# Re-timing the routing of the paired sorted jobs and the first group's base count across the vector, tensor and gpsimd streams of the attention phase

A Trainium2 kernel in raw Bass, reviewed for correctness before it was run.

## The reference

~~~python
import numpy as np
import jax
import jax.numpy as jnp
def _softmax(x, axis=-1):
    return jax.nn.softmax(x, axis=axis)
def _gelu(x):
    return jax.nn.gelu(x, approximate=True)
def _silu(x):
    return jax.nn.silu(x)
def _sigmoid(x):
    return jax.nn.sigmoid(x)
def _layernorm(x, axis=-1, eps=1e-05):
    m = jnp.mean(x, axis=axis, keepdims=True)
    v = jnp.var(x, axis=axis, keepdims=True)
    return (x - m) / jnp.sqrt(v + eps)
def _scatter_add(tgt, idx, src, axis=0):
    return tgt.at[idx].add(src)
def _segment_sum(src, seg, n):
    return jax.ops.segment_sum(src, seg, n)
kernel_name = 'mk_macaron_d1_jaxref_r8_a9ba8a'
def setup_inputs(seed: int=0):
    np.random.seed(seed)
    _w = jnp.asarray
    def _L0_attn_setup():
        import jax, jax.numpy as jnp
        import numpy as np
        NUM_HEADS = 16
        key = jax.random.key(seed)
        x = jax.random.normal(key, (4, 256, 128), dtype=jnp.float32)
        return {'x': x}
    _L0_attn_in = _L0_attn_setup()
    def _L0_ffn_setup():
        import jax, jax.numpy as jnp
        import numpy as np
        D_MODEL = 128
        NUM_EXPERTS = 8
        TOP_K = 2
        B, S = (4, 256)
        key = jax.random.key(seed)
        ks = jax.random.split(key, 7)
        scale_in = 1.0 / np.sqrt(D_MODEL)
        scale_hid = 1.0 / np.sqrt(2 * D_MODEL)
        return {'x': jax.random.normal(ks[0], (B, S, D_MODEL), dtype=jnp.float32), 'Wg': jax.random.normal(ks[1], (D_MODEL, NUM_EXPERTS), dtype=jnp.float32) * scale_in, 'bg': jnp.zeros((NUM_EXPERTS,), dtype=jnp.float32), 'W1': jax.random.normal(ks[2], (NUM_EXPERTS, D_MODEL, 2 * D_MODEL), dtype=jnp.float32) * scale_in, 'b1': jnp.zeros((NUM_EXPERTS, 2 * D_MODEL), dtype=jnp.float32), 'W2': jax.random.normal(ks[3], (NUM_EXPERTS, 2 * D_MODEL, D_MODEL), dtype=jnp.float32) * scale_hid, 'b2': jnp.zeros((NUM_EXPERTS, D_MODEL), dtype=jnp.float32)}
    _L0_ffn_in = _L0_ffn_setup()
    _d = {'L0_attn_x': _L0_attn_in['x'], 'L0_ffn_Wg': _L0_ffn_in['Wg'], 'L0_ffn_bg': _L0_ffn_in['bg'], 'L0_ffn_W1': _L0_ffn_in['W1'], 'L0_ffn_b1': _L0_ffn_in['b1'], 'L0_ffn_W2': _L0_ffn_in['W2'], 'L0_ffn_b2': _L0_ffn_in['b2']}
    _x0 = _d['L0_attn_x']
    _d['L0_attn_x'] = jax.random.normal(jax.random.fold_in(jax.random.key(seed), 1), (16, 512, 128), dtype=_x0.dtype)
    del _x0
    return _d
def reference(L0_attn_x, L0_ffn_Wg, L0_ffn_bg, L0_ffn_W1, L0_ffn_b1, L0_ffn_W2, L0_ffn_b2):
    def _L0_attn_ref(x):
        import jax, jax.numpy as jnp
        import numpy as np
        NUM_HEADS = 16
        B, T, D = x.shape
        H = NUM_HEADS
        hd = D // H
        xh = x.reshape(B, T, H, hd)
        x_centered = xh - jnp.mean(xh, axis=1, keepdims=True)
        corr = jnp.einsum('bthd,bThd->bhtT', x_centered, x_centered)
        corr = jax.nn.softmax(corr, axis=-1)
        out = jnp.einsum('bhtT,bThd->bthd', corr, xh)
        return out.reshape(B, T, D)
    def _L0_ffn_ref(x, Wg, bg, W1, b1, W2, b2):
        import jax, jax.numpy as jnp
        import numpy as np
        D_MODEL = 128
        NUM_EXPERTS = 8
        TOP_K = 2
        B, S = (4, 256)
        Bb, Ss, D = x.shape
        E = Wg.shape[1]
        xf = x.reshape(-1, D)
        logits = xf @ Wg + bg
        probs = jax.nn.softmax(logits, axis=-1)
        w, idx = jax.lax.top_k(probs, TOP_K)
        w = w / jnp.sum(w, axis=-1, keepdims=True)
        comb = jnp.sum(jax.nn.one_hot(idx, E, dtype=xf.dtype) * w[..., None], axis=1)
        h = jax.nn.relu(jnp.einsum('nd,edh->enh', xf, W1) + b1[:, None, :])
        y = jnp.einsum('enh,ehd->end', h, W2) + b2[:, None, :]
        out = jnp.einsum('end,ne->nd', y, comb)
        return out.reshape(Bb, Ss, D)
    x = L0_attn_x
    x = x + 0.5 * _L0_ffn_ref(_layernorm(x, axis=-1), L0_ffn_Wg, L0_ffn_bg, L0_ffn_W1, L0_ffn_b1, L0_ffn_W2, L0_ffn_b2)
    x = x + _L0_attn_ref(_layernorm(x, axis=-1))
    x = x + 0.5 * _L0_ffn_ref(_layernorm(x, axis=-1), L0_ffn_Wg, L0_ffn_bg, L0_ffn_W1, L0_ffn_b1, L0_ffn_W2, L0_ffn_b2)
    return x
_drawn_inputs = setup_inputs
def setup_inputs(seed=0):
    import zlib
    import numpy as np
    out = dict(_drawn_inputs(seed))
    spreads = {'L0_ffn_bg': (0.0, 0.1), 'L0_ffn_b1': (0.0, 0.1), 'L0_ffn_b2': (0.0, 0.1)}
    factors = {}
    for name, (base, spread) in spreads.items():
        noise = np.random.default_rng([zlib.crc32(name.encode()), seed]).standard_normal(out[name].shape)
        drawn = base * np.exp(spread * noise) if base else spread * noise
        out[name] = jnp.asarray(drawn.astype(out[name].dtype))
    for name, factor in factors.items():
        out[name] = (out[name] * factor).astype(out[name].dtype)
    return out
~~~

## The kernel before

This version passed the check below.

Parts that the change does not touch are left out, as marked.

~~~python
from contextlib import ExitStack
import concourse.bass as bass
import numpy as np
from concourse import mybir
P = 128
S, T, D = 16, 512, 128
J = T // P
E, F = 8, 256
C = F // P
TOPK = 2
AHEAD = 2
SMALL = 4
CHUNKS = 4
PAIR = E // CHUNKS
H, HD = 16, 8
Q = 4
G = H // Q
W = P // Q
UNITS = J * 2
RING = 6
SIDES = 2
EPS = 1e-5
CENTRED = float(T)
SCORE = 1.0 / CENTRED ** 2
UNIT = 4096.0
SHIFT = 50.0
NJOBS = 10, 12
EXTRA = 3
STEPPED = 5
MOST = max(NJOBS)
GROUP = 0, NJOBS[0], sum(NJOBS)
WHOLE = S - NJOBS[0]
JOBS = WHOLE + S - NJOBS[1]
PLACES = {"f_": JOBS - WHOLE, "a_": 2, "r_": 4}
SORTED = sum(NJOBS)
TILES = 2 * MOST + E - 1
TILE0 = 0, 2 * NJOBS[0] + E - 1, 2 * SORTED + 2 * (E - 1)
REGION = MOST * T + T
ROWS = E * REGION
SLOTS = MOST * TOPK * J
XNS = 5
LOW = -3.0e38
EARLY = WHOLE - 2
RUSH = WHOLE - 3, 13
TILED = WHOLE - 2
PAUSES = G * (RUSH[0] + 1), G * (RUSH[1] + 1)
PACE = 2, 4, 7, 8, 10, 12, 13, 16, 17, 20, 22, 24, 26, 27, 30, 32
LAST_PACE = 2, 3, 5, 6, 8, 9, 11, 12, 14, 15, 17, 18, 20, 21, 23, 24
COLLECTED = {14: (1, 1, 1, 1, 1, 1, 1, 2) * 2, 15: (1, 1, 1, 1, 1, 1, 1, 2) * 2}
COMBINED = {(14, 2): 0, (15, 0): 1, (15, 2): 2, (15, 3): 3}
COLLECTS = [(2, 2, 2, 2, 2, 2, 2, 2)] * 3 + [(2, 2, 2, 2, 2, 2, 0, 0)]
ADDED = {(0, 3): 8, (0, 4): 9, (0, 7): 10, (1, 0): 11, (1, 3): 12, (1, 4): 13, (1, 7): 14, (2, 0): 15,
         (2, 3): 16, (2, 4): 17, (2, 7): 18, (3, 0): 19, (3, 3): 20, (3, 4): 21}
ADDS = 1, 3, 4, 5
LAST_ADDS = 1, 3, 4, 5, 6, 7
F32, F16, I32 = mybir.dt.float32, mybir.dt.float16, mybir.dt.int32
F32R = mybir.dt.float32r
ALU = mybir.AluOpType
ACT = mybir.ActivationFunctionType
AX = mybir.AxisListType
IDENT, TIES = 0, P
MINUS_HALF, EPSILON, MINUS_ONE = TIES + E * E, TIES + E * E + 1, TIES + E * E + 2
BELOW = TIES + E * E + 3
IDENT16 = BELOW + P // 2
BACKWARD = IDENT16 + P // 2
UPTO = BACKWARD + E
START = UPTO + E * E
STEPS = START + E
INDEX = STEPS + MOST
INDEXED = INDEX + TILES
NCONST = INDEXED + TILES
# ... lines 72 to 108 left out
def job_at(s):
    return s - TILED + GROUP[1] + EXTRA if TILED <= s < RUSH[1] else None
def two_at(s):
    return (EARLY + 2 * s, EARLY + 2 * s + 1) if 0 <= s < RUSH[0] else None
def extra_at(i, step):
    x, odd = divmod(i - 1 - step, STEPPED)
    return GROUP[1] + x if odd == 0 and 0 <= x < EXTRA else None
def route_place(q):
    return q % PLACES["r_"]
def gate_row_place(n):
    return 1 if n == WHOLE else side(n)
# ... lines 120 to 123 left out
def early_at(n):
    return {early_base(q): q for q in range(EARLY)}.get(n)
def rows_slot(q):
    return 2 + q % 3 if q < EARLY else (q - EARLY) % XNS
def before_in_slot(q):
    return max([k for k in range(q) if rows_slot(k) == rows_slot(q)], default=None)
def third(m):
    return m % 3 if m < WHOLE * E else (m - WHOLE * E) % 3
def build(nc, x_in, wg_in, bg_in, w1_rows, b1_in, w2_rows, b2_in, const_in, gates_dram, sorted_rows, tile_rows, out):
    with ExitStack() as ctx:
        def sb(name, shape, dt=F32):
            return ctx.enter_context(nc.sbuf_tensor(name, shape, dt))
        def sem(name):
            return ctx.enter_context(nc.semaphore(name))
        def sems(name, n):
            return [sem(f"{name}_{k}") for k in range(n)]
        X = sb("X", [P, S * J * D])
        weights = sb("weights", [P, E, 4, F], F32R)
        WG = sb("WG", [P, W])
        WG_last = sb("WG_last", [P, E])
        b2T = sb("b2T", [P, E])
        K = sb("K", [P, NCONST])
# ... lines 146 to 155 left out
        moments, vare, rstd = [{a: sb(a + name, [P, PLACES[a]] + shape) for a in PLACES} for name, shape in (
            ("moments", [J, 2]), ("vare", [J]), ("rstd", [J]))]
        less, offset = [{a: sb(a + name, [P, PLACES[a], J]) for a in ("f_", "r_")} for name in ("less", "offset")]
        xn = sb("xn", [P, XNS, J, D])
        xnf = xn[:, 0:2, :, :]
# ... lines 161 to 179 left out
        rest = sb("rest", [P, J, E])
        after = sb("after", [P, J])
        diff = sb("diff", [P, J])
        pick = sb("pick", [P, 2, TOPK, J, E])
# ... lines 184 to 239 left out
        ps = ctx.enter_context(nc.psum_tensor("ps", [P, 8, T], F32))
        PREP, TURN = 6, 7
        MIX, MISC = 6, 7
        TILE_BACK = 6
# ... lines 244 to 277 left out
 r_counted r_pos r_placed r_slot r_exp r_weighed r_gate_one r_gates
 g_base g_zrowf g_zrow g_total g_count g_placed g_row g_home g_expert
 t_turned t_xh t_xl t_weights t_hidden t_high t_low t_expert t_y t_back t_out
 c_half c_added
 a_stats a_mean a_rstd a_xn a_value a_summed a_means a_cent a_square a_cleared a_high a_low a_norms a_rows
 a_turned a_operands a_scores a_probs a_mixed a_copied a_back a_recip a_normed a_added""".split()
# ... lines 284 to 458 left out
        def each(column):
            return const(column).to_broadcast([P, J])
        def norm_pool(pool, a, n, u):
            pool.wait_ge(sm[a + "mean"], n + 1)
            nc.gpsimd.tensor_tensor(vare[a][:, u, :], moments[a][:, u, :, 1], each(EPSILON), ALU.add).then_inc(sm[a + "vare"], 1)
# ... lines 464 to 575 left out
        def early_vector(dve, n, e):
            if e == 2 and early_at(n) is not None:
                route_stats(dve, early_at(n))
            if early_at(n - 1) is not None:
                if e in (2, 4, 5):
# ... lines 581 to 586 left out
        def early_scalar(act, n, e):
            if e == 5 and early_at(n) is not None:
                q = early_at(n)
                other = before_in_slot(q)
                if other is not None:
                    act.wait_ge(sent[other % XNS], 16 * TOPK * J * (other // XNS + 1))
                norm_rows_scaled(act, "r_", sorted_seq(q), q, route_place(q), q % 2,
                                 lambda rows, u, j: (xn[:, rows_slot(q), j, 0:D - 1], rows[:, 0:D - 1]), [])
            if e == 7 and early_at(n) is not None:
# ... lines 596 to 606 left out
        def early_gpsimd(pool, n, e):
            if e == 3 and early_at(n) is not None:
                norm_pool(pool, "r_", early_at(n), route_place(early_at(n)))
            if n < WHOLE - 1 and early_at(n - 2) is not None and e >= 4:
                send(pool, early_at(n - 2), e - 4)
# ... lines 612 to 616 left out
        def ffn_tensor(pe, first, last):
# ... lines 618 to 633 left out
            for n in range(first, last):
                for e in range(E):
# ... lines 636 to 645 left out
                    if m == WHOLE * E - 3:
                        pe.wait_ge(sm["a_cent"], 1)
                        pe.wait_ge(sm["r_pos"], EARLY)
                        attn_turn(pe, 0)
                    if m == WHOLE * E:
# ... lines 651 to 776 left out
        def ffn_vector(dve, first, last):
# ... lines 778 to 824 left out
            for n in range(first, last):
                for e in range(E):
# ... lines 827 to 841 left out
                        ffn_ranking(dve, 1)
                    if m == WHOLE * E:
                        ffn_low_rows(dve, WHOLE + 1)
                    if m == WHOLE * E + 2:
                        ffn_ranking(dve, WHOLE + 1)
                    if e == (4 if n == 0 else 3 if n == WHOLE else 1) and n < last - 1:
                        ffn_gating(dve, n + 1)
                    if e == 3 and n > first:
                        ffn_add(dve, n - 1)
                    if n < last - 2:
                        if e == 0 and n < WHOLE:
                            ffn_stats(dve, n + 2)
                        if e == 0 and n == WHOLE + 1:
                            ffn_stats(dve, n + 2)
                        if e == 6 and n >= WHOLE:
                            ffn_low_rows(dve, n + 2)
                        if e == 7:
                            ffn_ranking(dve, n + 2)
                    if n == WHOLE - 2:
                        if e == 0:
                            norm_stats(dve, "a_", 0, 0, 0)
                        if e == 3:
                            attn_norm_rows(dve, 0)
                        if e == 6:
                            attn_sum(dve, 0)
                    if n == WHOLE - 1:
                        if e == 0:
                            attn_centre(dve, 0)
                        if e == 2:
                            attn_low_rows(dve, 0)
                        if e == 3:
                            attn_shift(dve, 0)
                        if e == 7:
                            route_stats(dve, EARLY)
                            route_stats(dve, EARLY + 1)
                    if n < WHOLE:
                        early_vector(dve, n, e)
                    if (n - WHOLE, e) in ADDED:
                        at = ADDED[n - WHOLE, e]
                        add_half(dve, GROUP[1] + at // TOPK, at % TOPK)
            if last < JOBS:
                scale(last * E - 1)
            else:
                total_up(last * E - 2)
                u, e = side(JOBS - 1), E - 1
                dve.wait_ge(sm["f_expert"], JOBS * E)
                for h in range(2):
                    at = slice(h * T // 2, (h + 1) * T // 2)
                    nc.vector.scalar_tensor_tensor(part[:, e % 2, at], ps[:, output_bank(JOBS * E - 1), at], b2T[:, e:e + 1],
                                                   gates_on_all[u][:, e, at], ALU.add, ALU.mult).then_inc(sm["f_scaled"], 1)
                dve.wait_ge(sm["f_summed"], JOBS * (E - 1) - 1)
                for h in range(2):
                    at = slice(h * T // 2, (h + 1) * T // 2)
                    dve.wait_ge(sm["f_scaled"], JOBS * E + h)
                    nc.vector.tensor_tensor(acc[:, u, at], acc[:, u, at], part[:, e % 2, at], ALU.add).then_inc(sm["f_summed"], 1)
        def ffn_copy_rows(act, n):
            act.wait_ge(sm["f_turned"], n + 1)
            reached(act, sm["f_logits"], n)
            if early_at(n - 3) is not None:
                act.wait_ge(sm["r_logits"], early_at(n - 3) + 1)
            if n == WHOLE:
                act.wait_ge(sm["r_logits"], SORTED)
            nc.scalar.activation(xnT[:, :], ps[:, rows_bank(n), :], ACT.Copy).then_inc(sm["f_xnT"], 1)
        def ffn_copy_high(act, n):
            if n == WHOLE:
                act.wait_ge(sm["f_again"], 1)
                act.wait_ge(sm["t_hidden"], (TILE0[2] - 1) * C)
            elif n == WHOLE + 1:
                act.wait_ge(sm["t_hidden"], TILE0[2] * C)
# ... lines 911 to 1008 left out
        def ffn_gpsimd(pool, first, last):
# ... lines 1010 to 1014 left out
            if first == 0:
                norm_pool(pool, "f_", 0, place(0))
                second_half_of_w2(pool, 0)
                pool.wait_ge(sm["w1_shifted"], 2)
                shift_w1(pool, nc.gpsimd, 2)
                second_half_of_w2(pool, 1)
                shift_w1(pool, nc.gpsimd, 3)
                norm_pool(pool, "f_", 1, place(1))
                second_half_of_w2(pool, 2)
                second_half_of_w2(pool, 3)
            for n in range(first, last):
                for e in range(E):
# ... lines 1027 to 1031 left out
                    if (n < WHOLE - 2 or n == WHOLE + 1) and e == 1:
                        norm_pool(pool, "f_", n + 2, place(n + 2))
                    if n >= WHOLE:
                        c = sum(sum(s) for s in COLLECTED.values()) + sum(sum(job) for job in COLLECTS[:n - WHOLE]) + sum(COLLECTS[n - WHOLE][:e])
# ... lines 1036 to 1039 left out
                    if n == WHOLE - 2 and e == 1:
                        norm_pool(pool, "a_", 0, 0)
                    if n == WHOLE - 1 and e == 1:
                        attn_square_rows(pool, 0)
                    if n == WHOLE - 1 and e == 2:
                        attn_values(pool, 0)
            if last < JOBS:
                total_up(last * E - 1)
        def route_stats(dve, q):
            if q < GROUP[1]:
                dve.wait_ge(x_loaded(sorted_seq(q)), 16)
            else:
                dve.wait_ge(sm["a_added"], (sorted_seq(q) + 1) * G // SIDES)
            norm_stats(dve, "r_", sorted_seq(q), q, route_place(q))
        def route_rows(dve, q):
            other = before_in_slot(q)
            if other is not None:
                dve.wait_ge(sent[other % XNS], 16 * TOPK * J * (other // XNS + 1))
            norm_rows(dve, "r_", sorted_seq(q), q, route_place(q), q % 2, lambda rows, u, j: (xn[:, rows_slot(q), j, 0:D - 1], rows[:, 0:D - 1]),
                      [("f_turned", WHOLE)] if q >= EARLY else [])
        def route_turn(pe, q):
            pe.wait_ge(sm["r_xn"], q + 1)
            for j in range(J):
                ins = nc.tensor.transpose(ps[:, PREP if q < EARLY else MISC, j * P:(j + 1) * P], xn[:, rows_slot(q), j, :], ident)
            ins.then_inc(sm["r_turned"], 1)
        def route_logits(pe, q):
# ... lines 1066 to 1069 left out
        def route_counts(pe, q):
# ... lines 1071 to 1078 left out
            ins.then_inc(sm["r_counted"], 1)
        def group_base(pe, y):
            last = GROUP[y + 1] - 1
            pe.wait_ge(sm["r_run"], last)
# ... lines 1083 to 1141 left out
        def route_copy_rows(dve, q):
# ... lines 1143 to 1145 left out
            nc.vector.tensor_copy(xnT[:, :], ps[:, MISC, :]).then_inc(sm["r_xnT"], 1)
        def route_copy_logits(dve, q):
            dve.wait_ge(sm["r_logits"], q + 1)
            nc.vector.tensor_copy(rlg[:, :, :], logits_ps).then_inc(sm["r_lg"], 1)
        def route_rank(dve, q, parts=range(3)):
# ... lines 1151 to 1162 left out
            if 1 in parts:
# ... lines 1164 to 1167 left out
                dve.wait_ge(sm["r_ranked"], 11 * q + 6)
                nc.vector.tensor_reduce(after[:, :], rest[:, :, :], AX.X, ALU.max).then_inc(sm["r_ranked"], 1)
                dve.wait_ge(sm["r_ranked"], 11 * q + 7)
                nc.vector.tensor_tensor(diff[:, :], after[:, :], rtop[:, :], ALU.subtract).then_inc(sm["r_diff"], 1)
                nc.vector.tensor_tensor(alike[:, :, :], rest[:, :, :], column(after), ALU.is_equal).then_inc(sm["r_ranked"], 1)
            if 2 in parts:
                dve.wait_ge(sm["r_ranked"], 11 * q + 8)
# ... lines 1175 to 1207 left out
        def group_start(dve, y):
            reached(dve, sm["g_total"], y)
            nc.vector.memset(taken[:, GROUP[y] % 2, 0, :], 0.0).then_inc(sm["r_cleared"], 1)
        def group_tails(dve, y):
            dve.wait_ge(sm["g_base"], y + 1)
            nc.vector.tensor_tensor(zrowf[:, :], count_ps, K[:, START:START + E], ALU.add).then_inc(sm["g_zrowf"], 1)
            dve.wait_ge(sm["g_zrowf"], y + 1)
            nc.vector.tensor_copy(zrow[:, y, :], zrowf[:, :]).then_inc(sm["g_zrow"], 1)
        def group_counts(dve, y):
# ... lines 1217 to 1442 left out
        def attn_tensor(pe, a, b):
            for g in range(a, b):
                s, hg = g // G, g % G
                job, earlier, two, two_earlier = job_at(s), job_at(s - 1), two_at(s), two_at(s - 1)
                for k in range(UNITS):
                    n = g * UNITS + k
# ... lines 1449 to 1455 left out
                        ffn_back(pe, WHOLE - 1)
                    if k == (4 if g == 0 else 0) and g + 1 < S * G:
                        if g == 0:
                            pe.wait_ge(sm["f_added"], WHOLE)
                        reached(pe, sm["a_normed"], (g - 1) // SIDES)
                        if hg == 0 and earlier is not None:
                            pe.wait_ge(sm["r_pos"], earlier + 1)
                        if hg == 0 and two_earlier is not None:
                            pe.wait_ge(sm["r_pos"], two_earlier[1] + 1)
                        if g == PAUSES[0]:
                            pe.wait_ge(sm["r_pos"], GROUP[1] + EXTRA)
                        if g == PAUSES[1]:
                            pe.wait_ge(sm["f_xl"], WHOLE + 1)
                        if hg == 1 and two is not None:
                            pe.wait_ge(sm["r_xnT"], two[0] + 1)
                        if hg == 2 and two is not None:
                            pe.wait_ge(sm["r_xnT"], two[1] + 1)
                        elif hg == 2 and job is not None:
                            pe.wait_ge(sm["r_xnT"], job + 1)
                        elif hg == 2 and s + 1 < S:
                            pe.wait_ge(sm["a_cent"], s + 2)
                        attn_turn(pe, g + 1)
                    if k == 2 and hg == 0 and s == RUSH[1] - 1:
                        pe.wait_ge(sm["a_operands"], g + 2)
                        group_base(pe, 1)
                    if k == 2 and hg == 0 and s in RUSH:
                        pe.wait_ge(sm["a_operands"], g + 2)
                        group_total(pe, RUSH.index(s))
                    if k == 2 and hg == 1 and two is not None:
                        pe.wait_ge(sm["a_operands"], g + 2)
                        route_logits(pe, two[0])
                    if k == 2 and hg == 2 and (two is not None or job is not None):
                        pe.wait_ge(sm["a_operands"], g + 2)
                        route_logits(pe, job if two is None else two[1])
                    if k == 2 and hg == 3 and two is not None:
                        pe.wait_ge(sm["a_operands"], g + 2)
                        route_counts(pe, two[0])
                        if s == RUSH[0] - 1:
                            group_base(pe, 0)
                    if k == 4 and g % SIDES == 0 and g > a:
                        if hg == 2 and (two is not None or job is not None):
                            pe.wait_ge(sm["r_lg"], (job if two is None else two[1]) + 1)
                        if g + 1 < S * G:
                            pe.wait_ge(sm["a_operands"], g + 2)
                        if hg == 0 and s == RUSH[1] - 1:
                            pe.wait_ge(sm["g_zrowf"], 2)
                        if hg == 0 and s in RUSH:
                            pe.wait_ge(sm["g_count"], RUSH.index(s) + 1)
                        attn_back(pe, g // SIDES - 1)
                    if k == 4 and hg == 1 and s + 1 < S:
                        pe.wait_ge(sm["a_operands"], g + 2)
                        if two is not None:
                            pe.wait_ge(sm["r_lg"], two[0] + 1)
                        attn_means(pe, s + 1)
                    if k == 6 and hg == 0 and two is not None:
                        pe.wait_ge(sm["a_operands"], g + 2)
                        reached(pe, sm["a_normed"], g // SIDES)
                        route_turn(pe, two[0])
                    if k == 6 and hg == 1 and (two is not None or job is not None):
                        pe.wait_ge(sm["a_cent"], s + 2)
                        route_turn(pe, job if two is None else two[1])
                    if k == 6 and hg == 3 and two is not None:
                        pe.wait_ge(sm["r_pos"], two[0] + 1)
                        route_counts(pe, two[1])
                    if k == 6 and hg == 3 and job is not None:
                        pe.wait_ge(sm["a_operands"], g + 2)
                        route_counts(pe, job)
        def attn_norm_rows(dve, s):
            norm_rows(dve, "a_", s, s, s % 2, s % 2, lambda rows, u, j: (xna[:, j, :], rows),
                      [("a_cent", s), ("a_means", s), ("a_value", s)])
        def attn_sum(dve, s):
            dve.wait_ge(sm["a_xn"], s + 1)
            nc.vector.tensor_reduce(summed[:, :], xna[:, :, :].rearrange("p j d -> p d j"), AX.X, ALU.add).then_inc(sm["a_summed"], 1)
        def attn_centre(dve, s):
            dve.wait_ge(sm["a_xn"], s + 1)
            dve.wait_ge(sm["a_means"], s + 1)
            reached(dve, sm["a_square"], s)
# ... lines 1533 to 1579 left out
            for sd in range(SIDES):
                at = sd * (HD + 1)
                ins = nc.vector.reciprocal(recip[:, sd, :], back[:, :, at + HD])
            ins.then_inc(sm["a_recip"], 1)
            dve.wait_ge(sm["a_recip"], m + 1)
            for sd in range(SIDES):
                at = sd * (HD + 1)
                ins = nc.vector.tensor_tensor(normed[:, sd, :, :], back[:, :, at:at + HD],
                                              recip[:, sd, :].unsqueeze(2).to_broadcast([P, J * Q, HD]), ALU.mult)
            ins.then_inc(sm["a_normed"], 1)
            dve.wait_ge(sm["a_normed"], m + 1)
            for sd in range(SIDES):
                at = (half * SIDES + sd) * Q * HD
                ins = nc.vector.tensor_tensor(rows[:, :, at:at + Q * HD], rows[:, :, at:at + Q * HD],
                                              normed[:, sd, :, :].rearrange("p (j q) i -> p j (q i)", j=J), ALU.add)
            ins.then_inc(sm["a_added"], 1)
        def attn_vector(dve, a, b):
            for g in range(a, b):
                s, hg = g // G, g % G
                job, earlier, two, two_earlier = job_at(s), job_at(s - 1), two_at(s), two_at(s - 1)
                more = s + 1 < S
                if hg == 0 and earlier is not None:
                    route_slots(dve, earlier)
                if hg == 0 and two_earlier is not None:
                    route_slots(dve, two_earlier[1])
                if hg == 1 and two is not None:
                    route_copy_rows(dve, two[0])
                if g == 0:
                    norm_stats(dve, "a_", 1, 1, 1)
                    ffn_add(dve, WHOLE - 1)
                if g % SIDES == 0 and g > a:
                    attn_copy(dve, g // SIDES - 1)
                if g + 1 < S * G:
                    attn_operands(dve, g + 1)
                if hg == 1 and two is not None:
                    route_copy_logits(dve, two[0])
                if hg == 2 and two is not None:
                    route_copy_logits(dve, two[1])
                if hg == 2 and job is not None:
                    route_copy_logits(dve, job)
                if hg == 0 and s == RUSH[1] - 1:
                    group_tails(dve, 1)
                if hg == 0 and s in RUSH:
                    group_counts(dve, RUSH.index(s))
                if hg == 0 and more:
                    if WHOLE <= s + 1:
                        dve.wait_ge(sm["c_added"], s + 2 - WHOLE)
                    if s > 0:
                        norm_stats(dve, "a_", s + 1, s + 1, (s + 1) % 2)
                if hg == 0 and two is not None:
                    route_rows(dve, two[0])
                    route_rows(dve, two[1])
                if hg == 1 and more:
                    attn_norm_rows(dve, s + 1)
                    attn_sum(dve, s + 1)
                if hg == 1 and job is not None:
                    route_rows(dve, job)
                if hg == 2 and more:
                    attn_high_rows(dve, s + 1)
                    attn_low_rows(dve, s + 1)
                if g % SIDES == 0 and g > a:
                    attn_finish(dve, g // SIDES - 1)
                if hg == 1 and more:
                    attn_centre(dve, s + 1)
                if hg == 2 and more:
                    attn_shift(dve, s + 1)
                if hg == 0 and s in RUSH:
                    group_tiles(dve, RUSH.index(s))
                if hg == 1 and two_earlier is not None:
                    route_gates(dve, two_earlier[1])
                if hg == 1 and two is not None:
                    route_rank(dve, two[0], (0, 1))
                    route_copy_rows(dve, two[1])
                if hg == 2 and two is not None:
                    route_rank(dve, two[0], (2,))
                if hg == 1 and job is not None:
                    route_copy_rows(dve, job)
                if hg == 1 and earlier is not None:
                    route_gates(dve, earlier)
                if hg == 0 and job is not None:
                    route_stats(dve, job)
                if hg == 3 and two is not None:
                    route_gates(dve, two[0])
                    if s == RUSH[0] - 1:
                        group_tails(dve, 0)
                    route_slots(dve, two[0])
                    route_rank(dve, two[1])
                    if s + 1 < RUSH[0]:
                        route_stats(dve, two_at(s + 1)[0])
                        route_stats(dve, two_at(s + 1)[1])
                if s == TILED - 1 and 0 < hg <= EXTRA:
                    route_stats(dve, GROUP[1] + hg - 1)
                if s == S - 1 and hg == 1:
                    ffn_stats(dve, WHOLE + 2)
                if hg == 3 and job is not None:
                    route_rank(dve, job)
                if hg == 3 and WHOLE <= s + 2 < S:
                    combine_half(dve, s + 2 - WHOLE, 0)
                    combine_half(dve, s + 2 - WHOLE, 1)
                if (s, hg) in COMBINED:
                    combine_half(dve, GROUP[1] + COMBINED[s, hg], 0)
                    combine_half(dve, GROUP[1] + COMBINED[s, hg], 1)
        def attn_scalar(act, a, b):
            for n in range(a * UNITS, b * UNITS):
                s = n // (G * UNITS)
                act.wait_ge(sm["a_scores"], n + 1)
                if n == RING - 2:
                    act.wait_ge(sm["f_back"], WHOLE)
                for y in range(2):
                    if n == PAUSES[y] * UNITS + 4:
                        act.wait_ge(sm["t_back"], TILE0[y + 1])
                    if n == PAUSES[y] * UNITS + 5:
                        tiles_stored(act, TILE0[y + 1])
                    if n == PAUSES[y] * UNITS:
                        act.wait_ge(sm["g_home"], y + 1)
                reached(act, sm["a_mixed"], max((n - RING) // 2 + 1, PAUSES[leg(n) - 1] * J if leg(n) else 0))
                nc.scalar.activation(ring[ring_at(n)], ps[:, score_banks(n), :], ACT.Exp, scale=SCORE).then_inc(sm["a_probs"], 1)
                if n % (G * UNITS) == 2 and job_at(s - 1) is not None:
                    route_second(act, job_at(s - 1))
                if n % (G * UNITS) == 2 and two_at(s - 1) is not None:
                    route_second(act, two_at(s - 1)[1])
                if n % (G * UNITS) == 20 and two_at(s) is not None:
                    route_second(act, two_at(s)[0])
        def attn_clear_rows(pool):
            pool.wait_ge(sm["f_scaled"], WHOLE * E - E)
            nc.gpsimd.memset(rows16[:, :, :, 3 * HD:], 0.0).then_inc(sm["a_cleared"], 1)
            pool.wait_ge(sm["a_cleared"], 1)
            nc.gpsimd.memset(rows16[:, 0, :, 3 * HD:3 * HD + 1], UNIT).then_inc(sm["a_cleared"], 1)
        def attn_square_rows(pool, s):
            pool.wait_ge(sm["a_cent"], s + 1)
            reached(pool, sm["a_norms"], s)
            rows = cent[:, :, :].rearrange("p j d -> p (j d)")
            nc.gpsimd.tensor_tensor(square[:, :, :].rearrange("p h i -> p (h i)"), rows, rows, ALU.mult).then_inc(sm["a_square"], 1)
        def attn_values(pool, s):
            pool.wait_ge(sm["a_xn"], s + 1)
            reached(pool, sm["a_mixed"], (s - 1) * G * J)
            for sd in range(SIDES):
                at = sd * (HD + 1)
                rows = xna[:, :, :].rearrange("p j (m r c) -> p (j m) r c", m=G // SIDES, r=SIDES)[:, :, sd, :]
                ins = nc.gpsimd.tensor_copy(
                    value[:, s % 2, sd, :, :, :, at:at + HD].rearrange("p j m q i -> p (j m) q i"),
                    rows.rearrange("p a (q i) -> p a q i", i=HD))
            ins.then_inc(sm["a_value"], 1)
        def attn_gpsimd(pool, s, half):
            job, earlier, two_earlier = job_at(s), job_at(s - 1), two_at(s - 1)
            if s == 0:
                earlier = early_at(WHOLE - 3)
            more = s + 1 < S
            q = s + 2 - WHOLE
            first = s * G * UNITS
            def paced(i):
                pool.wait_ge(sm["a_probs"], first + (LAST_PACE if s in RUSH else PACE)[i])
            for i in range(8 * half, 8 * half + 8):
                if s == 0 and i == 0:
                    norm_pool(pool, "r_", EARLY, route_place(EARLY))
                    norm_pool(pool, "r_", EARLY + 1, route_place(EARLY + 1))
                if i == 2 and more:
                    norm_pool(pool, "a_", s + 1, (s + 1) % 2)
                if i == 4 and job is not None:
                    norm_pool(pool, "r_", job, route_place(job))
                if i == 7 and more:
                    attn_square_rows(pool, s + 1)
                if i == 9 and more:
                    attn_values(pool, s + 1)
                if i == 15 and two_at(s + 1) is not None:
                    for after in two_at(s + 1):
                        norm_pool(pool, "r_", after, route_place(after))
                if s == TILED - 1 and i in (9, 12, 15):
                    extra = GROUP[1] + (9, 12, 15).index(i)
                    norm_pool(pool, "r_", extra, route_place(extra))
                if s == S - 1 and i == 10:
                    norm_pool(pool, "f_", WHOLE + 2, place(WHOLE + 2))
                if two_earlier is not None:
                    paced(i)
                    send(pool, two_earlier[i // (TOPK * J)], i % (TOPK * J))
                elif earlier is not None and (i % 2 == 0 if s < RUSH[1] else i in (0, 2, 4, 6, 8, 10, 12, 13)):
                    paced(i)
                    send(pool, earlier, (i + 1) // 2)
                if q == 0 and i in (0, 1, 2, 3, 5, 7, 9, 11):
                    paced(i)
                    collect(pool, 0, i if i < 4 else i // 2 + 2)
                if 0 < q < NJOBS[0] and i % 2 == 1 and i < 12:
                    paced(i)
                    collect(pool, q, i // 2 + 2)
                if 0 <= q < NJOBS[0] - 1 and i in (13, 15):
                    paced(i)
                    collect(pool, q + 1, i // 2 - 6)
                if s in COLLECTED:
                    paced(i)
                    c = sum(sum(COLLECTED[k]) for k in COLLECTED if k < s) + sum(COLLECTED[s][:i])
                    for at in range(c, c + COLLECTED[s][i]):
                        collect(pool, GROUP[1] + at // (TOPK * J), at % (TOPK * J))
        @block.gpsimd
        def _(pool):
            nc.gpsimd.memset(WG[:, :], 0.0).then_inc(sm["set_up"], 1)
            nc.gpsimd.memset(xn[:, :, :, D - 1:D], 1.0).then_inc(sm["set_up"], 1)
            nc.gpsimd.memset(ones[:, :], 1.0)
            nc.gpsimd.memset(ones16[:, :], 1.0)
            nc.gpsimd.memset(zeros[:, :], 0.0).then_inc(sm["set_up"], 1)
            nc.gpsimd.memset(value[:, :, :, :, :, :, :], 0.0).then_inc(sm["value_set"], 1)
            pool.wait_ge(sm["value_set"], 1)
# ... lines 1781 to 1792 left out
            for half in range(2 * TILED, PAUSES[1] // 2):
                attn_gpsimd(pool, half // 2, half % 2)
            norm_pool(pool, "f_", WHOLE, place(WHOLE))
            norm_pool(pool, "f_", WHOLE + 1, place(WHOLE + 1))
            for half in range(PAUSES[1] // 2, 2 * S):
                attn_gpsimd(pool, half // 2, half % 2)
# ... lines 1799 to 1881 left out
        def _(dve):
            def first_stream(i):
# ... lines 1884 to 1893 left out
                if extra_at(i, 0) is not None:
                    route_rows(dve, extra_at(i, 0))
                if extra_at(i, 1) is not None:
                    route_copy_rows(dve, extra_at(i, 1))
                if extra_at(i, 2) is not None:
                    route_copy_logits(dve, extra_at(i, 2))
                for part in range(3):
                    if extra_at(i, 2 + part) is not None:
# ... lines 1902 to 1938 left out
def kernel(**inputs):
# ... lines 1940 to 1945 left out
    args = [nc.dram_tensor(n, a.shape, F32, kind="ExternalInput").ap() for n, a in arrays.items()]
    out = nc.dram_tensor("out", (S, T, D), F32, kind="ExternalOutput").ap()
    gates_dram = nc.dram_tensor("gates", (2, E, T), F32, kind="Internal").ap()
    sorted_rows = [nc.dram_tensor(f"sorted_{y}", (ROWS, D), F32, kind="Internal").ap() for y in range(2)]
    tile_rows = [nc.dram_tensor(f"tiles_{y}", ((TILE0[y + 1] - TILE0[y]) * T, D), F32, kind="Internal").ap() for y in range(2)]
# ... lines 1951 to 1953 left out
~~~

## The change

The change spreads the routing work of the two jobs handled per sequence more evenly over the four head groups. The second job's statistics, normalisation and rows move later, the first job's ranking finishes one head group earlier, and the next pair's first statistics also move earlier. With the ranking complete sooner, the first group's base count and tail rows are computed in head group 2 instead of 3. This relieves the crowded vector work in head group 3 and makes the tail-row addresses available earlier.

~~~diff
--- before.py
+++ after.py
@@ -872,9 +872,8 @@
                         if e == 3:
                             attn_shift(dve, 0)
                         if e == 7:
                             route_stats(dve, EARLY)
-                            route_stats(dve, EARLY + 1)
                     if n < WHOLE:
                         early_vector(dve, n, e)
                     if (n - WHOLE, e) in ADDED:
                         at = ADDED[n - WHOLE, e]
@@ -1486,16 +1485,18 @@
                         route_logits(pe, two[0])
                     if k == 2 and hg == 2 and (two is not None or job is not None):
                         pe.wait_ge(sm["a_operands"], g + 2)
                         route_logits(pe, job if two is None else two[1])
+                        if s == RUSH[0] - 1:
+                            group_base(pe, 0)
                     if k == 2 and hg == 3 and two is not None:
                         pe.wait_ge(sm["a_operands"], g + 2)
                         route_counts(pe, two[0])
-                        if s == RUSH[0] - 1:
-                            group_base(pe, 0)
                     if k == 4 and g % SIDES == 0 and g > a:
                         if hg == 2 and (two is not None or job is not None):
                             pe.wait_ge(sm["r_lg"], (job if two is None else two[1]) + 1)
+                        if hg == 2 and s == RUSH[0] - 1:
+                            pe.wait_ge(sm["g_zrowf"], 1)
                         if g + 1 < S * G:
                             pe.wait_ge(sm["a_operands"], g + 2)
                         if hg == 0 and s == RUSH[1] - 1:
                             pe.wait_ge(sm["g_zrowf"], 2)
@@ -1610,12 +1611,12 @@
                 if g % SIDES == 0 and g > a:
                     attn_copy(dve, g // SIDES - 1)
                 if g + 1 < S * G:
                     attn_operands(dve, g + 1)
-                if hg == 1 and two is not None:
-                    route_copy_logits(dve, two[0])
                 if hg == 2 and two is not None:
                     route_copy_logits(dve, two[1])
+                    if s == RUSH[0] - 1:
+                        group_tails(dve, 0)
                 if hg == 2 and job is not None:
                     route_copy_logits(dve, job)
                 if hg == 0 and s == RUSH[1] - 1:
                     group_tails(dve, 1)
@@ -1627,12 +1628,14 @@
                     if s > 0:
                         norm_stats(dve, "a_", s + 1, s + 1, (s + 1) % 2)
                 if hg == 0 and two is not None:
                     route_rows(dve, two[0])
-                    route_rows(dve, two[1])
                 if hg == 1 and more:
                     attn_norm_rows(dve, s + 1)
                     attn_sum(dve, s + 1)
+                if hg == 1 and two is not None:
+                    route_copy_logits(dve, two[0])
+                    route_rows(dve, two[1])
                 if hg == 1 and job is not None:
                     route_rows(dve, job)
                 if hg == 2 and more:
                     attn_high_rows(dve, s + 1)
@@ -1649,25 +1652,23 @@
                     route_gates(dve, two_earlier[1])
                 if hg == 1 and two is not None:
                     route_rank(dve, two[0], (0, 1))
                     route_copy_rows(dve, two[1])
-                if hg == 2 and two is not None:
                     route_rank(dve, two[0], (2,))
+                if hg == 2 and two_at(s + 1) is not None:
+                    route_stats(dve, two_at(s + 1)[0])
                 if hg == 1 and job is not None:
                     route_copy_rows(dve, job)
                 if hg == 1 and earlier is not None:
                     route_gates(dve, earlier)
                 if hg == 0 and job is not None:
                     route_stats(dve, job)
+                if hg == 0 and two is not None:
+                    route_stats(dve, two[1])
                 if hg == 3 and two is not None:
                     route_gates(dve, two[0])
-                    if s == RUSH[0] - 1:
-                        group_tails(dve, 0)
                     route_slots(dve, two[0])
                     route_rank(dve, two[1])
-                    if s + 1 < RUSH[0]:
-                        route_stats(dve, two_at(s + 1)[0])
-                        route_stats(dve, two_at(s + 1)[1])
                 if s == TILED - 1 and 0 < hg <= EXTRA:
                     route_stats(dve, GROUP[1] + hg - 1)
                 if s == S - 1 and hg == 1:
                     ffn_stats(dve, WHOLE + 2)
@@ -1731,20 +1732,20 @@
                 pool.wait_ge(sm["a_probs"], first + (LAST_PACE if s in RUSH else PACE)[i])
             for i in range(8 * half, 8 * half + 8):
                 if s == 0 and i == 0:
                     norm_pool(pool, "r_", EARLY, route_place(EARLY))
-                    norm_pool(pool, "r_", EARLY + 1, route_place(EARLY + 1))
                 if i == 2 and more:
                     norm_pool(pool, "a_", s + 1, (s + 1) % 2)
                 if i == 4 and job is not None:
                     norm_pool(pool, "r_", job, route_place(job))
+                if i == 4 and two_at(s) is not None:
+                    norm_pool(pool, "r_", two_at(s)[1], route_place(two_at(s)[1]))
                 if i == 7 and more:
                     attn_square_rows(pool, s + 1)
                 if i == 9 and more:
                     attn_values(pool, s + 1)
                 if i == 15 and two_at(s + 1) is not None:
-                    for after in two_at(s + 1):
-                        norm_pool(pool, "r_", after, route_place(after))
+                    norm_pool(pool, "r_", two_at(s + 1)[0], route_place(two_at(s + 1)[0]))
                 if s == TILED - 1 and i in (9, 12, 15):
                     extra = GROUP[1] + (9, 12, 15).index(i)
                     norm_pool(pool, "r_", extra, route_place(extra))
                 if s == S - 1 and i == 10:
~~~

## The check

The check is the build for the chip, then a run in the instruction-level simulator with its race detector on. The run must end, and the outputs must be finite and agree with the reference within bounds. The ways it can end:

A. it passes
B. a data race: two accesses to the same memory (SBUF, PSUM or DRAM) that nothing orders, a PSUM bank conflict among them
C. a semaphore race: a wait that different increments can meet, or an increment or clear that is not ordered with a wait and can change what the wait sees
D. deadlock or hang: instructions wait on each other for ever, whether the build finds the cycle, the simulator stops, or the run times out
E. NaN or inf turns up in an output or on the way
F. wrong values: finite, but they differ from the reference by more than the check allows
G. a read of memory that was never written or still holds another tile's data, or an access out of bounds
H. the build refuses the kernel: no space, an operand or instruction that the hardware rules do not allow, or a check of the builder such as low-precision accumulation
I. the chip stops the program with an error

## The review, before the run

Constants: `WHOLE`=6, `EARLY`=4, `RUSH`=(3, 13), and `two_at(0..2)` = (4,5), (6,7), (8,9).

**Order of statistics.** Vector now issues `route_stats` for 4 (end of FFN), 5 (s=0, hg 0), 6 (s=0, hg 2), 7, 8, 9, then 10 to 12 at s=3. Gpsimd issues `norm_pool` for 4 (i=0), 5 (i=4), 6 (i=15), 7, 8, 9, then 10. Both are monotone, so each `n + 1` wait still counts the right increment. At s=2, `two_at(3)` is None on both sides.

**Places and row slots.** `route_place` is q%4. Job 8 reuses place 0 after job 4's rows, and job 9 reuses place 1 after job 5's rows at s=0, hg 1. Job 9's rows reuse slot 0 and still wait for job 4's sends. Safe.

**Deadlock at hg 1.** `route_rows(two[1])` needs gpsimd to reach i=4. By then gpsimd has passed at most `PACE[3]`=8 exponentials, all from hg 0. None of those need vector work from hg 1. `attn_square_rows` at i=7 waits for `a_cent`, which vector produces after those rows. PE at k=4 waits for `r_lg`, which vector now reaches after `attn_sum` and before `attn_centre`. No cycle.

**Ranking part 2 moved to hg 1.** It follows `route_gates(two_earlier[1])` on the same engine. `route_slots(two_earlier[1])` at hg 0 has already consumed the previous count, so `taken` and `pick` are free. `route_copy_logits(two[1])` comes after the whole ranking of `two[0]`, so `rlg` is safe.

**`group_base(pe, 0)` progress.** It waits for `r_run` ≥ 9. The second group's call sits before `route_gates(20)` on vector, and the old first-group call sat before `route_slots(8)`. The increment must therefore come from ranking. Ranking of job 8 now ends in hg 1, so the wait is met. The new `g_zrowf` wait protects `count_ps` from `attn_back`.

**Bank 7 at s=2, hg 2.** This place deserves the least trust. `TURN` and `MISC` are both bank 7. The waits on `a_operands`, `r_lg`, `r_pos`, `g_zrowf` and `g_count` around `attn_turn`, `attn_means` and `attn_back` indicate that logits and counts live there too.

Elsewhere PE fills that bank, vector reads it, and a semaphore returns it to PE. At k=2 PE now runs `route_logits(pe, ... two[1])`, then `group_base(pe, 0)`, with no wait for `r_lg` between them. That wait, `sm["r_lg"]` ≥ 10, comes only at k=4.

Vector runs `route_copy_logits(dve, two[1])`, which waits only for `r_logits` ≥ 10. It then runs `group_tails(dve, 0)`, which waits for `g_base`. The logits copy is therefore ordered after `route_logits` but not against the `group_base` write.

`r_run` ≥ 9 already holds when PE arrives. PE has just waited for `a_operands` ≥ 12, and vector issues that after job 8's ranking. PE can start the base matmul while vector reads `logits_ps`. Both use all 128 partitions.

Disjoint columns do not help on the chip. The Trainium skill's PSUM page says accesses by two engines to one bank and quadrant collide at any address.

The old position was clean. `r_lg` ≥ 10 was awaited at hg 2, k=4. At hg 3 vector waited for `g_base` in `group_tails` before `route_slots` read the counts.

The body of `group_base` is partly hidden. A wait for `r_lg` inside it would close this, but its visible wait is `r_run` only. A detector that looks only at overlapping bytes might also let it pass if the columns are disjoint.

**Numerics.** Jobs 0 to 8 still make up the base, because `route_rank(9)` follows. No accumulation is open in bank 7 for a start flag to disturb. No shape or dtype changes.

Chances: A 32%, B 57%, C 2%, D 4%, E 1%, F 2%, G 1%, H 0.5%, I 0.5%.

Forecast: B.

## The result

The version failed with a data race.

~~~text
PsumBankConflict: PSUM bank conflict (core 0): DVE READ(ps) and the earlier PE WRITE(ps) both use PSUM bank 7, partitions 0-31, and nothing orders them: the earlier instruction is PE instruction #1246 and engine DVE is only synchronized with PE instructions through #1245. Two engines may not access one 2048-byte PSUM bank within the same 32-partition quadrant at the same time, reads included and whether or not their bytes overlap (here partitions 0-127 on PE and 0-127 on DVE): the bank is one single-ported RAM per partition and the hardware does not arbitrate. On trn2 the NEFF runs to completion and NRT reports TRAINIUM_NC_ERROR_TYPE_PSUM_COLLISION (NRT_EXEC_COMPLETED_WITH_ERR, code 1004), a colliding read can return corrupted data and a colliding Activation or DVE write is mostly dropped; measured for every pairing of a PE write, an Activation read or write and a DVE read or write in one block, clean across quadrants and across banks. Order the two with a semaphore wait, or put them on different banks. (neuron-cc's scheduler fences such pairs, in a pass concourse does not run; Tile serializes the accesses to each PSUM bank.)
Prior Instruction I-5338 :  PE Matmult wait:S[r_run]>=9 out=[dt.float32@ps_set+3712:[[4096, 128], [1, 8]]] in=[dt.float16@taken_set+40:[[80, 128], [1, 8]], dt.float16@ones16_set:[[128, 128], [1, 128]]] start_tensor_calc=True stop_tensor_calc=True tile_size=(128, 128) tile_position=(0, 0)  update:S[g_base]++1
Current Instruction I-17153 : DVE TensorCopy wait:S[r_logits]>=10 out=[dt.float32@rlg_set:[[32, 128], [1, 32]]] in=[dt.float32@ps_set+3584:[[4096, 128], [1, 32]]]  update:S[r_lg]++1
~~~

## The repair

A later version passed the same check. Against the failing version:

~~~diff
--- before.py
+++ after.py
@@ -1479,21 +1479,21 @@
                         group_base(pe, 1)
                     if k == 2 and hg == 0 and s in RUSH:
                         pe.wait_ge(sm["a_operands"], g + 2)
                         group_total(pe, RUSH.index(s))
                     if k == 2 and hg == 1 and two is not None:
                         pe.wait_ge(sm["a_operands"], g + 2)
                         route_logits(pe, two[0])
                     if k == 2 and hg == 2 and (two is not None or job is not None):
                         pe.wait_ge(sm["a_operands"], g + 2)
-                        route_logits(pe, job if two is None else two[1])
                         if s == RUSH[0] - 1:
                             group_base(pe, 0)
+                        route_logits(pe, job if two is None else two[1])
                     if k == 2 and hg == 3 and two is not None:
                         pe.wait_ge(sm["a_operands"], g + 2)
                         route_counts(pe, two[0])
                     if k == 4 and g % SIDES == 0 and g > a:
                         if hg == 2 and (two is not None or job is not None):
                             pe.wait_ge(sm["r_lg"], (job if two is None else two[1]) + 1)
                         if hg == 2 and s == RUSH[0] - 1:
                             pe.wait_ge(sm["g_zrowf"], 1)
                         if g + 1 < S * G:
~~~

## Why

**The two instructions.** `RUSH[0]` is 3, so the guard `s == RUSH[0] - 1` holds at s = 2. There `two_at(2)` is (8, 9), and hg 2 is g = 10. At k = 2 the failing PE stream runs, in this order:

- `route_logits(pe, job if two is None else two[1])`, for job 9, which brings `r_logits` to 10;
- `group_base(pe, 0)`, which waits for `r_run` ≥ `last` = `GROUP[1] - 1` = 9.

On vector, `route_copy_logits(dve, two[1])` waits with `dve.wait_ge(sm["r_logits"], q + 1)`, that is 10. The tool prints exactly these waits: `wait:S[r_run]>=9` with `update:S[g_base]++1` on the PE matmul, and `wait:S[r_logits]>=10` with `update:S[r_lg]++1` on the copy.

**Why nothing orders them.** The count of 10 is reached by PE work issued before `group_base`. The copy's wait therefore says nothing about the base matmul. In the other direction, the wait for `r_lg` ≥ 10 that the printed PE stream shows stands at k = 4, after that matmul. This matches "engine DVE is only synchronized with PE instructions through #1245" while the earlier instruction is #1246.

**Why it is one bank.** A bank holds 512 fp32 columns, so bank 7 starts at 3584. The copy reads 3584 to 3615, and the matmul writes 3712 to 3719. The bytes do not overlap, but bank and partitions do, and the checker counts that as a conflict.

**Why the old place was clean.** `group_base` stood at hg 3, k = 2. PE had by then passed the `r_lg` ≥ 10 wait of hg 2, k = 4, so the copy had finished. Vector next read the counts through `group_tails`, which waits for `g_base`.

**The repair.** It swaps two PE calls: `group_base(pe, 0)` now comes before `route_logits`. PE completes matmuls in program order, so `r_logits` ≥ 10 now also implies that the base matmul is complete. One existing wait covers both writes. After that, PE is held at k = 4 by `r_lg` ≥ 10 and `g_zrowf` ≥ 1, which cover the logits copy and the tails' read. `route_logits` writing after the base does no harm, because the base matmul is finished by then, the logits lie in other columns, and a start flag clears status bits and leaves data in place. This is a cure by ordering, and the later version passes.

**What is unrelated.** The moved `route_stats`, `norm_pool` and `route_rows` calls and the earlier part of the ranking all remain in the passing version. So do the move of `group_tails(dve, 0)` and its `g_zrowf` wait. Moving the base count to hg 2 is also sound; only its place behind `route_logits` was wrong.

**Not settled.** Waiting for `r_lg` ≥ 10 between the two PE calls should also order the pair, at the price of a PE stall; not run. The runs do not show whether the two accesses would overlap in time, or what values the failing version would have produced.

## On a chip

Yes, if the two accesses overlap in time: the Trainium skill's PSUM page says the hardware does not arbitrate between two engines in one bank and quadrant, even at disjoint columns, so the run can end with status 1004 and the logits read by the copy can be corrupted. The base matmul follows directly behind the matmul that releases the copy, so an overlap is plausible, but no chip run is shown.

## The review in hindsight

The review was right, and it named the exact pair. The step that decided it was asking which PE work the copy's wait really covers: "The logits copy is therefore ordered after `route_logits` but not against the `group_base` write."

It then closed the two escapes visible in the code. It showed that `r_run` ≥ 9 would not hold PE back until the copy was over, and that `r_lg` ≥ 10 was awaited only at k = 4. Comparing with the old position, where that `r_lg` wait came first, showed that the move itself had dropped the ordering.

It also did not let disjoint columns excuse the pair. The tool's offsets, 3584 and 3712, confirm that the columns are disjoint and that the bank rule alone makes the conflict. The 32% left for a pass rested on a hidden wait and on how the detector judges disjoint columns, both of which it stated.

## What to carry to other kernels

When a PSUM write moves to a new place in the PE stream, list every other engine's access to that bank near the new place, and check, for each one, that a wait its engine has passed by then can be met only after an increment on the moved write, on a later PE matmul or on a later PE drain (directly or through another engine's wait), or that PE waits for that access before the moved write. A semaphore covers only the PE work up to the instruction that raises it; that semaphore does not order a matmul placed just behind that instruction with the reader it releases. Placing the extra matmul ahead of the signalling one lets the existing wait cover both writes for that reader; earlier accesses to the bank, later writes to it and any accumulation still open in it have to be checked separately. Disjoint columns in one bank and quadrant are no protection.
